# A change to a kernel

A Trainium2 kernel in raw Bass. Each change is traced through the code before it is run; then its result is given, and at the end why.

## The inputs

From the reference program:

~~~python
kernel_name = 'mk_adaln_d1_jaxref_r8_4af303'
_drawn_inputs = setup_inputs
def setup_inputs(seed: int=0):
    np.random.seed(seed)
    _w = jnp.asarray
    def _L0_attn_setup():
        import jax, jax.numpy as jnp
        import numpy as np
        D = 128
        H = 16
        HD = D // H
        EPS = 1e-06
        def _rmsnorm(x, w):
            xf = x.astype(jnp.float32)
            var = jnp.mean(xf * xf, axis=-1, keepdims=True)
            return (w * (xf * jax.lax.rsqrt(var + EPS))).astype(x.dtype)
        key = jax.random.key(seed)
        ks = jax.random.split(key, 10)
        B, N = (2, 256)
        s = 0.02
        return {'x': jax.random.normal(ks[0], (B, N, D), jnp.float32), 'Wq': jax.random.normal(ks[1], (D, D + H), jnp.float32) * s, 'bq': jnp.zeros((D + H,), jnp.float32), 'Wk': jax.random.normal(ks[2], (D, D), jnp.float32) * s, 'bk': jnp.zeros((D,), jnp.float32), 'Wv': jax.random.normal(ks[3], (D, D), jnp.float32) * s, 'bv': jnp.zeros((D,), jnp.float32), 'Wo': jax.random.normal(ks[4], (D, D), jnp.float32) * s, 'bo': jnp.zeros((D,), jnp.float32), 'qn_w': jnp.ones((HD,), jnp.float32), 'kn_w': jnp.ones((HD,), jnp.float32)}
    _L0_attn_in = _L0_attn_setup()
    def _L0_ffn_setup():
        import jax, jax.numpy as jnp
        import numpy as np
        TOP_K = 2
        key = jax.random.key(seed)
        k1, k2, k3 = jax.random.split(key, 3)
        B, S, H, E, D = (4, 128, 128, 32, 128)
        x = jax.random.normal(k1, (B, S, H), dtype=jnp.float32)
        router_w = jax.random.normal(k2, (E, H), dtype=jnp.float32) * (1.0 / np.sqrt(H))
        bound = float(np.sqrt(6.0 / ((1.0 + 0.01 ** 2) * H)))
        expert_weights = jax.random.uniform(k3, (E, H, D), dtype=jnp.float32, minval=-bound, maxval=bound)
        return {'x': x, 'router_w': router_w, 'expert_weights': expert_weights}
    _L0_ffn_in = _L0_ffn_setup()
    _L0_c = _w((lambda *s: np.random.randn(*s).astype(np.float32) * 0.05)(32, 128))
    _L0_wmod = _w((lambda *s: np.random.randn(*s).astype(np.float32) * 0.05)(128, 6 * 128) * 128 ** (-0.5))
    _d = {'L0_attn_x': _L0_attn_in['x'], 'L0_attn_Wq': _L0_attn_in['Wq'], 'L0_attn_bq': _L0_attn_in['bq'], 'L0_attn_Wk': _L0_attn_in['Wk'], 'L0_attn_bk': _L0_attn_in['bk'], 'L0_attn_Wv': _L0_attn_in['Wv'], 'L0_attn_bv': _L0_attn_in['bv'], 'L0_attn_Wo': _L0_attn_in['Wo'], 'L0_attn_bo': _L0_attn_in['bo'], 'L0_attn_qn_w': _L0_attn_in['qn_w'], 'L0_attn_kn_w': _L0_attn_in['kn_w'], 'L0_ffn_router_w': _L0_ffn_in['router_w'], 'L0_ffn_expert_weights': _L0_ffn_in['expert_weights'], 'L0_c': _L0_c, 'L0_wmod': _L0_wmod}
    _x0 = _d['L0_attn_x']
    _d['L0_attn_x'] = jax.random.normal(jax.random.fold_in(jax.random.key(seed), 1), (32, 256, 128), dtype=_x0.dtype)
    del _x0
    return _d
def setup_inputs(seed=0):
    import zlib
    import numpy as np
    out = dict(_drawn_inputs(seed))
    spreads = {'L0_attn_bq': (0.0, 0.8),
     'L0_attn_bk': (0.0, 2.0),
     'L0_attn_bv': (0.0, 0.8),
     'L0_attn_bo': (0.0, 0.3),
     'L0_attn_qn_w': (1.0, 0.6),
     'L0_attn_kn_w': (1.0, 0.6)}
    factors = {'L0_attn_Wq': 8.0, 'L0_attn_Wk': 8.0, 'L0_attn_Wv': 8.0, 'L0_attn_Wo': 8.0}
    for name, (base, spread) in spreads.items():
        noise = np.random.default_rng([zlib.crc32(name.encode()), seed]).standard_normal(out[name].shape)
        drawn = base * np.exp(spread * noise) if base else spread * noise
        out[name] = jnp.asarray(drawn.astype(out[name].dtype))
    for name, factor in factors.items():
        out[name] = (out[name] * factor).astype(out[name].dtype)
    return out
~~~

## The kernel

This version passes the check below. Parts that the changes do not touch are left out, as marked.

~~~python
import numpy as np
import concourse.bass as bass
import concourse.mybir as mybir
F32 = mybir.dt.float32
BF16 = mybir.dt.bfloat16
I32 = mybir.dt.int32
U32 = mybir.dt.uint32
ALU = mybir.AluOpType
ACT = mybir.ActivationFunctionType
AX = mybir.AxisListType
P = 128
NB, NT = 32, 256
TB = NT // P
H, HD = 16, 8
E, TOPK = 32, 2
# ... lines 16 to 25 left out
UG = 4
PS = 2
XB = 4
YB = 4
FB = 4
# ... lines 31 to 33 left out
TABLE_STEPS = 10
# ... lines 35 to 47 left out
CHUNKS = [Chunk(c) for c in range(len(CUTS) - 1)]
INNER, LAST = CHUNKS[:-1], CHUNKS[-1]
PIECES = sum(k.pieces for k in INNER)
GROUPS_T = LAST.pieces
# ... lines 52 to 63 left out
def combined_in(s):
    for k in INNER:
        n = k.lo + s - (k.end + 1)
        if k.lo <= n < k.hi:
            return n
    return None
# ... lines 70 to 72 left out
DEPTH = 9
LAG = 5
DRAIN = NB + 3
BANK = {"hT": 0, "qkv0": 1, "qkv1": 0, "qkT": 0, "mT": 1, "o20": 1, "o21": 0, "onT": 0, "wo": 0, "h2T": 1, "lg": 0, "rank": 1, "tab": 1}
GA, GABO, SB, CB, GB, MODS = range(6)
def build(nc, x, Wq, bq, Wk, bk, Wv, bv, Wo, bo, qn_w, kn_w, router_w, expert_w, c_in, wmod, out):
# ... lines 79 to 88 left out
    with ctx:
# ... lines 90 to 203 left out
        xsT = [sb(f"xsT{i}", [P, UG * P]) for i in range(XB)]
# ... lines 205 to 221 left out
        in_bank = [t[:].rearrange("p a b -> p (a b)") for t in st_ps] + [o_ps[:]]
# ... lines 223 to 276 left out
        xt_ld = [sem(f"xt_ld{i}") for i in range(XB)]
        xsT_ps, xsT_d, ye_ps, ye_d = sem("xsT_ps"), sem("xsT_d"), sem("ye_ps"), sem("ye_d")
# ... lines 279 to 281 left out
        yg_ld = [sem(f"yg_ld{i}") for i in range(FB)]
        f_ld = [sem(f"f_ld{i}") for i in range(FB)]
        mix_d, of_d = sem("mix_d"), sem("of_d")
        out_st = [sem(f"out_st{i}") for i in range(FB)]
# ... lines 286 to 289 left out
        def wait(eng, s, n):
            if isinstance(n, int) and n <= 0:
                return
            eng.wait_ge(s, n)
# ... lines 294 to 305 left out
        def of_norms(task):
            def call(ahead, b4):
                if ahead is not None or b4 is not None:
                    task(*norm_stage(ahead, b4), ahead, b4)
            return call
        def of_batch(task):
            def call(b, *which):
                if b is not None:
                    task(b, *which)
            return call
        def past_first(task, b):
            if b is not None and not (isinstance(b.n, int) and b.n == 0):
                task(b)
        def run(step):
            for s, *batches in steps():
                step(s, *batches)
# ... lines 322 to 328 left out
        def _(sp):
# ... lines 330 to 337 left out
            def load_x(dst, s, b):
                sp.dma_start(dst, x[b].rearrange("(p t) f -> p t f", t=TB) if isinstance(b, int)
                             else x[bass.ds(b, 1)].rearrange("o (p t) f -> (o p) t f", t=TB)).then_inc(s, 16)
            def mod_rows(dst, s, b, lo, n):
                row = mod_d[b, lo * P:(lo + n) * P] if isinstance(b, int) else \
# ... lines 343 to 349 left out
            def load_bias(b):
                if isinstance(b.n, int) and b.n == 0:
                    sp.wait_ge(bias_st, 16)
                wait(sp, qkv_d, TB * (b.n - 1))
                row = bias_d[b.n] if isinstance(b.n, int) else bias_d[bass.ds(b.n, 1)].rearrange("o f -> (o f)")
                sp.dma_start(bias_p[:, b.par], row.partition_broadcast(P)).then_inc(bp_ld[b.par], 16)
            @of_batch
            def load_x_out(b):
                if isinstance(b.n, int) and b.n == 0:
# ... lines 359 to 363 left out
            def store_x1(b):
                wait(sp, x1_done, b.n + 1)
                dst = x1_d[b.n] if isinstance(b.n, int) else x1_d[bass.ds(b.n, 1)].rearrange("o t f -> (o t) f")
                sp.dma_start(dst.rearrange("(p t) f -> p t f", t=TB), x1[:, b.par]).then_inc(x1_st[b.par], 16)
            @of_batch
            def store_parts(b):
# ... lines 370 to 381 left out
            def load_heads(b, j):
                if isinstance(b.n, int) and b.n == 0:
# ... lines 384 to 403 left out
            def rows_complete(chunk):
                for i in range(2):
                    sp.wait_ge(scat[i], 16 * TOPK * TB * chunk.hi // 2)
                sp.wait_ge(lead_st[chunk.set], 16 * lead_stores[chunk.set])
                sp.wait_ge(table_d, chunk.c + 1)
            def load_pieces(s):
                if pieces_of(s) is None:
                    return
                chunk, first = pieces_of(s)
                if s == chunk.start:
                    rows_complete(chunk)
                wait(sp, xsT_ps, pieces_until(s - 1))
                rows = unit_values(mybir.EngineType.SP, chunk, first * UG, PS * UG, ROWS_E - UR)
                for k in range(PS * UG):
                    sp.dma_start(xs_sb[:, s % 2, k, :], xs_d[chunk.set][bass.ds(rows[k], UR), :]).then_inc(xs_ld[s % 2], 16)
            def store_pieces(s):
                if pieces_of(s) is None:
                    return
                chunk, first = pieces_of(s)
                sp.wait_ge(ye_d, pieces_until(s + 1))
                sp.dma_start(ys_d[chunk.c][first * UG * UR:(first + PS) * UG * UR, :].rearrange("(u p) f -> p u f", p=P),
                             ys_sb[:, s % 2]).then_inc(ys_st[s % 2], 16)
            def final_loads(b):
                sp.wait_ge(x1_st[b % 2], 16 * (b // 2 + 1))
                wait(sp, of_d, b - (FB - 1))
                sp.dma_start(x1_f[:, b % FB], x1_d[b].rearrange("(p t) f -> p t f", t=TB)).then_inc(f_ld[b % FB], 16)
                mod_rows(gb_f[:, b % FB], f_ld[b % FB], b, GB, 1)
            def final_store(b):
                sp.wait_ge(of_d, b + 1)
                sp.dma_start(out[b].rearrange("(p t) f -> p t f", t=TB), of[:, b % FB]).then_inc(out_st[b % FB], 16)
            def step(s, ahead, b0, b1, b2, b3, b4, b5, b6, b7, b8):
                load_bias(b0)
# ... lines 436 to 451 stand in the diff
                    sp.dma_start(xs_tail[:, i, k, :], xs_d[LAST.set][bass.ds(rows[k], UR), :]).then_inc(xt_ld[i], 16)
            store_pieces(NB + DEPTH - 2)
            rows_complete(LAST)
            sp.wait_ge(xsT_ps, PIECES)
            b = combined_in(NB + DEPTH - 4) + 1
            for g in range(GROUPS_T):
# ... lines 458 to 469 stand in the diff
            for n in range(b, NB):
                final_store(n)
                if n + FB < NB:
                    final_loads(n + FB)
            for i in range(FB):
                sp.wait_ge(out_st[i], 16 * NB // FB)
        @block.gpsimd
        def _(gp):
# ... lines 478 to 510 left out
            def scale_wqkv(b):
                if isinstance(b.n, int) and b.n == 0:
# ... lines 513 to 518 left out
                if isinstance(b.n, int) and b.n == 0:
# ... lines 520 to 554 left out
            def x_plus_bias(b):
                wait(gp, xo_ld[b.par], 32 * (b.nth + 1))
                wait(gp, x1_done, b.n)
                gp.nop(nofuse=True)
                nc.gpsimd.tensor_tensor(xga[:], x_o[:, b.par], mod_o[:, b.par, 1:2, :].broadcast_to([P, TB, P]),
                                        ALU.add).then_inc(xga_d, 1)
            @of_batch
            def scale_wo(b):
                wait(gp, xo_ld[b.par], 32 * (b.nth + 1))
                wait(gp, wo_ps, b.n - 1)
                gp.nop(nofuse=True)
                nc.gpsimd.tensor_tensor(wo_b[:, b.par], wo[:], mod_o[:, b.par, 0, :], ALU.mult).then_inc(wob_d, 1)
            @of_batch
            def scale_ln2(b):
                wait(gp, xh2_d, b.n + 1)
                wait(gp, h2_d, b.n)
                gp.nop(nofuse=True)
                nc.gpsimd.tensor_tensor(h2a[:], xh2[:], mod_o[:, b.par, 3:4, :].broadcast_to([P, TB, P]),
                                        ALU.mult).then_inc(h2a_d, 1)
            @of_batch
            def shift_ln2(b):
                wait(gp, h2a_d, b.n + 1)
                wait(gp, scat[b.par], 64 * b.nth)
                gp.nop(nofuse=True)
                nc.gpsimd.tensor_tensor(h2[:, b.par], h2a[:], mod_o[:, b.par, 2:3, :].broadcast_to([P, TB, P]),
                                        ALU.add).then_inc(h2_d, 1)
            @of_batch
            def less_largest(b):
                wait(gp, top_d, b.n + 1)
                wait(gp, elg_d, b.n)
                gp.nop(nofuse=True)
                nc.gpsimd.tensor_tensor(dlg[:, :, 0:E], lg[:], top[:, :, 0:1].broadcast_to([P, TB, E]), ALU.subtract).then_inc(dlg_d, 1)
                nc.gpsimd.tensor_tensor(dlg[:, :, E:E + TOPK], top[:, :, 0:TOPK], top[:, :, 0:1].broadcast_to([P, TB, TOPK]),
                                ALU.subtract).then_inc(dlg_d, 1)
            @of_batch
            def chosen(b):
                wait(gp, oh_d, b.n + 1)
                wait(gp, rank_ps, b.n)
                gp.nop(nofuse=True)
                nc.gpsimd.tensor_tensor(mask[:], oh[:, 0], oh[:, 1], ALU.add).then_inc(mask_d, 1)
            @of_batch
            def chosen_ranks(b):
# ... lines 597 to 600 left out
                nc.gpsimd.tensor_tensor(ohr[:].rearrange("p j t e -> p j (t e)"), oh[:].rearrange("p j t e -> p j (t e)"),
                                rk[:].rearrange("p t e -> p (t e)").unsqueeze(1).broadcast_to([P, TOPK, TB * E]),
                                ALU.mult).then_inc(ohr_d, 1)
            @of_batch
            def keep_index(b):
                wait(gp, topi_d, b.n + 1)
                gp.nop(nofuse=True)
                nc.gpsimd.tensor_copy(idx_all[:, bass.ts(b.n, TOPK * TB)].rearrange("p (j t) -> p j t", t=TB),
                                      topi[:, :, 0:TOPK].rearrange("p t j -> p j t")).then_inc(idxa_d, 1)
            @of_batch
            def keep_weights(b):
                wait(gp, rsum_d, b.n + 1)
                gp.nop(nofuse=True)
                nc.gpsimd.tensor_tensor(p_all[:, bass.ts(b.n, TOPK * TB)].rearrange("p (j t) -> p j t", t=TB),
                                        elg[:, :, E:E + TOPK].rearrange("p t j -> p j t"),
                                        rsum[:].unsqueeze(1).broadcast_to([P, TOPK, TB]), ALU.mult).then_inc(p_d, 1)
            @of_batch
            def keep_slot(b):
                wait(gp, slot_d, b.n + 1)
                gp.nop(nofuse=True)
                nc.gpsimd.tensor_copy(slot_all[:, bass.ts(b.n, TOPK * TB)], slot[:, b.par]).then_inc(slota_d, 1)
            @of_batch
            def scatter(b, k):
                chunk = chunk_of(b.n)
                if chunk.c >= SETS and b.n == chunk.lo and k == 0:
                    gp.wait_ge(xsT_ps, pieces_until(CHUNKS[chunk.c - SETS].end))
# ... lines 627 to 630 left out
            def gather(n, ks):
                chunk = chunk_of(n)
                if n == chunk.lo and ks[0] == 0:
                    gp.wait_ge(look, 4 * (chunk.c + 1))
                    if chunk is LAST:
                        for i in range(YB):
                            gp.wait_ge(yt_st[i], 16 * GROUPS_T // YB)
# ... lines 638 to 640 left out
                if ks[0] == 0:
                    wait(gp, mix_d, MIX * (n - FB) + 2 * TB)
                gp.nop(nofuse=True)
                for k in ks:
                    pair = n * TOPK * TB + k
                    nc.gpsimd.indirect_dma_start(
                        yg[:, n % FB, k, :], None, ys_d[chunk.c],
                        bass.IndirectOffsetOnAxis(ap=gidx[:, pair:pair + 1], axis=0)).then_inc(yg_ld[n % FB], 16)
# ... lines 649 to 657 stand in the diff
                scale_wo(b4)
                low_part(b1)
                keep_slot(b7)
                scale_wqkv(b0)
                gather_in(s, 2)
                chosen(b6)
                scale_ln2(b5)
                keep_index(b6)
                chosen_ranks(b6)
                shift_ln2(b5)
                max_lead(b2)
                max_lead_wide(b2)
                max_rest(b2)
                gather_in(s, 3)
                scatter(b6, 0)
# ... lines 673 to 683 stand in the diff
        @block.scalar
        def _(act):
            act.preload_act_table_set("natural_log_exp_and_others")
            act.wait_ge(c_ld, 16)
            nc.scalar.activation(sc[:], c_sb[:], ACT.Exp, scale=-1.0).then_inc(s_exp, 1)
            for dst, src in (
                (wqkv[:, 2 * P:3 * P], Wv), (wqkv[:, 3 * P:QKVG], Wq[:, P:P + H]),
                (bqkv[:, 2 * P:3 * P], bv.partition_broadcast(NB)), (bqkv[:, 3 * P:QKVG], bq[P:P + H].partition_broadcast(NB)),
# ... lines 692 to 698 left out
            nc.scalar.activation(cT[:], misc[0][:, 0:NB], ACT.Copy).then_inc(cT_done, 1)
# ... lines 700 to 716 left out
            def norms_log(k, part, ahead, b4):
                log_var(k, mv[:, part, 1], 1.0, 0, mv_d, lnv[:, part], lnv_d)
            @of_norms
            def norms_seed(k, part, ahead, b4):
                rsqrt_seed(k, lnv[:, part], lnv_d, y[:, part], y_d)
# ... lines 722 to 727 left out
            def h1_transposed(b):
                wait(act, hT_ps, b.n + 1)
                wait(act, qkv_ps, TB * b.n)
                nc.scalar.activation(hT[:], misc[BANK["hT"]][:, 0:NT], ACT.Copy).then_inc(hT_d, 1)
# ... lines 732 to 743 left out
            norms_log(Batch(0, 0, 0), None)
            norms_seed(Batch(0, 0, 0), None)
            act.wait_ge(saT_ps, 1)
            nc.scalar.activation(saT[:], misc[1][:, 0:NB], ACT.Copy).then_inc(saT_d, 1)
            nc.scalar.activation(caT[:], misc[1][:, NB:2 * NB], ACT.Copy, bias=1.0).then_inc(caT_d, 1)
# ... lines 749 to 752 left out
            nc.scalar.activation(rwT[:], misc[0][:, 0:E], ACT.Copy).then_inc(rwT_done, 1)
# ... lines 754 to 760 left out
            def gate_exp(b):
# ... lines 762 to 766 left out
                elif b.n < 8 * SETS:
                    zero_leads(b.n // 8, 4 * (b.n % 8), 4)
            @of_batch
            def high_part(b):
                wait(act, qkT_ps, b.n + 1)
                wait(act, parts_st, 64 * b.n)
                for k in range(2):
                    nc.scalar.activation(parts[:, k, 0], misc[BANK["qkT"]][:, k * NT:(k + 1) * NT], ACT.Copy,
                                         scale=w_col[:, k:k + 1]).then_inc(hi_d, 1)
            @of_batch
            def middle_part(b):
                wait(act, rest_d, b.n + 1)
                wait(act, parts_st, 64 * b.n)
                nc.scalar.activation(parts[:, :, 1], rest[:], ACT.Copy).then_inc(mid_d, 1)
            @of_batch
            def max_rows(b):
                wait(act, mT_ps, b.n + 1)
                wait(act, mrow_ld, 16 * b.n)
                nc.scalar.activation(mrows[:], misc[BANK["mT"]][0:2 * H, 0:NT], ACT.Copy).then_inc(mrows_d, 1)
# ... lines 786 to 791 left out
            def out_transposed(b, g):
                wait(act, pv_d, GROUPS * b.n + g + 1)
                wait(act, o2_ps, TB * b.n)
                nc.scalar.activation(oT[:, g, :], o_ps[:, 0:NT], ACT.Copy).then_inc(oT_d, 1)
            @of_batch
            def on_transposed(b):
                wait(act, onT_ps, b.n + 1)
                wait(act, wo_ps, b.n)
                nc.scalar.activation(onT[:], misc[BANK["onT"]][:, 0:NT], ACT.Copy).then_inc(onT_d, 1)
            @of_batch
            def ln2_normalise(b):
                wait(act, shift_d, b.n + LAG + 1)
                wait(act, h2a_d, b.n)
                normalise(x1[:, b.par], TB, xh2, xh2_d)
            @of_batch
            def h2_transposed(b):
                wait(act, h2T_ps, b.n + 1)
                wait(act, lg_ps, b.n)
                nc.scalar.activation(h2T[:], misc[BANK["h2T"]][:, 0:NT], ACT.Copy).then_inc(h2T_d, 1)
            @of_batch
            def router_exp(b):
                wait(act, dlg_d, 2 * (b.n + 1))
                wait(act, esum_d, b.n)
                wait(act, p_d, b.n)
                nc.scalar.activation(elg[:], dlg[:], ACT.Exp).then_inc(elg_d, 1)
            def rows_in(s, i):
                if pieces_of(s) is None:
                    return
                g = pieces_until(s) + i
                act.wait_ge(xsT_ps, g + 1)
                wait(act, ye_ps, g - 1)
                nc.scalar.activation(xsT[g % 2][:], in_stage(s, g), ACT.Copy).then_inc(xsT_d, 1)
            def rows_back(s, i):
                if pieces_of(s) is None:
                    return
                g = pieces_until(s) + i
                act.wait_ge(ye_ps, g + 1)
                wait(act, ys_st[s % 2], 16 * stores_until(s, s % 2))
                nc.scalar.activation(ys_sb[:, s % 2, i * UG:(i + 1) * UG].rearrange("p k f -> p (k f)"), out_stage(s, g),
                                     ACT.Copy).then_inc(ye_d, 1)
            def attention_step(s, ahead, b0, b1, b2, b3, b4, b5, b6, b7, b8):
                exp_head(b3, 2)
                exp_head(b3, 3)
                high_part(b1)
# ... lines 836 to 838 left out
                middle_part(b1)
# ... lines 840 to 842 left out
                past_first(ln1_normalise, b0)
                rows_in(s, 0)
                ln2_normalise(b5)
# ... lines 846 to 848 left out
                on_transposed(b4)
                exp_head(b3, 10)
                past_first(h1_transposed, b0)
# ... lines 852 to 859 left out
                squares(b0)
                exp_head(b3, 15)
                out_transposed(b3, 2)
                rms_log(b0)
                norms_log(ahead, b4)
                h2_transposed(b5)
                rms_seed(b0)
                norms_seed(ahead, b4)
                router_exp(b7)
                out_transposed(b3, 3)
                exp_head(b2, 0)
                exp_head(b2, 1)
# ... lines 872 to 887 stand in the diff
                else:
                    drain_step(s, *batches)
            run(step)
            act.wait_ge(table_d, LAST.c + 1)
            for i in range(2):
                act.wait_ge(ys_st[i], 16 * stores_until(INNER[-1].end, i))
            def results(g):
                act.wait_ge(ye_ps, PIECES + g + 1)
                wait(act, yt_st[g % YB], 16 * (g // YB))
                nc.scalar.activation(ys_tail[:, g % YB].rearrange("p k f -> p (k f)"), out_bank[g % XB], ACT.Copy).then_inc(ye_d, 1)
            def store_group(g):
# ... lines 899 to 905 stand in the diff
        def _(dve):
            v = nc.vector
            v.memset(eps[:, 0:1], LN_EPS).then_inc(dve_const, 1)
            v.memset(eps[:, 1:2], RMS_EPS).then_inc(dve_const, 1)
            dve.wait_ge(s_exp, 1)
            v.tensor_scalar(sgn[:], sc[:], 1.0, None, ALU.add).then_inc(s_e1, 1)
            dve.wait_ge(s_e1, 1)
            v.reciprocal(mag[:], sgn[:]).then_inc(s_e1, 1)
# ... lines 914 to 925 left out
            def norms_stats(k, part, ahead, b4):
                if ahead is not None:
                    wait(dve, xp_ld[ahead.par], 16 * (ahead.nth + 1))
                    for t in range(TB):
                        ins = v.bn_stats(st[:, t], x_p[:, ahead.par, t])
                if b4 is not None:
# ... lines 932 to 936 left out
            def norms_aggregate(k, part, ahead, b4):
                wait(dve, st_d, k + 1)
                dve.nop(nofuse=True)
                for t in range(part.start, part.stop):
                    ins = v.bn_aggr(mv[:, t], st[:, t])
                ins.then_inc(mv_d, 1)
            @of_norms
            def norms_newton_a(k, part, ahead, b4):
                newton_a(k, y[:, part], -0.5, y_d, n1[:, part], n1_d)
            @of_norms
            def norms_newton_b(k, part, ahead, b4):
                newton_b(k, mv[:, part, 1], LN_EPS, n1[:, part], n1_d, n1b[:, part], n1b_d)
            @of_norms
            def norms_newton_c(k, part, ahead, b4):
                if ahead is not None:
                    wait(dve, xh1_d, ahead.n)
                if b4 is not None:
                    wait(dve, xh2_d, b4.n)
                newton_c(k, y[:, part], n1b[:, part], n1b_d, rstd[:, part], rstd_d)
            @of_norms
            def norms_shift(k, part, ahead, b4):
                wait(dve, rstd_d, k + 1)
                v.scalar_tensor_tensor(shift[:, part], mv[:, part, 0], -1.0, rstd[:, part], ALU.mult, ALU.mult).then_inc(shift_d, 1)
            first = Batch(0, 0, 0)
            norms_stats(first, None)
            norms_aggregate(first, None)
# ... lines 963 to 967 left out
            norms_newton_a(first, None)
            norms_newton_b(first, None)
            norms_newton_c(first, None)
            norms_shift(first, None)
# ... lines 972 to 1033 left out
            def heads_out(qc):
                return misc[BANK[f"o2{qc}"]][:].rearrange("p (h w) -> p h w", w=VW)
            @of_batch
            def denominator(b, qc):
                wait(dve, eg_d, b.n + 1)
                wait(dve, o2_ps, TB * b.n + qc + 1)
                v.scalar_tensor_tensor(den[:, qc], eg[:, b.par, qc], 1.0, heads_out(qc)[:, :, HD], ALU.add,
                                       ALU.mult).then_inc(den_d, 1)
            @of_batch
            def factor(b, qc):
                wait(dve, den_d, TB * b.n + qc + 1)
                v.reciprocal(fac[:, qc], den[:, qc]).then_inc(fac_d, 1)
            @of_batch
            def gated_out(b, qc):
                wait(dve, fac_d, TB * b.n + qc + 1)
                wait(dve, onT_ps, b.n)
                v.tensor_tensor(on[:, qc].rearrange("p (h d) -> p h d", d=HD), heads_out(qc)[:, :, 0:HD],
                                fac[:, qc].unsqueeze(2).broadcast_to([P, H, HD]), ALU.mult).then_inc(on_d, 1)
            @of_batch
            def residual(b):
                wait(dve, xga_d, b.n + 1)
                wait(dve, xh2_d, b.n - 1)
                wait(dve, x1_st[b.par], 16 * b.nth)
                wait(dve, wo_ps, b.n + 1)
                v.tensor_tensor(x1[:, b.par], misc[BANK["wo"]][:, 0:NT].rearrange("p (t f) -> p t f", f=P), xga[:],
                                ALU.add).then_inc(x1_done, 1)
            @of_batch
            def logits_out(b):
                wait(dve, lg_ps, b.n + 1)
                wait(dve, dlg_d, 2 * b.n)
                v.tensor_copy(lg[:].rearrange("p t e -> p (t e)"), misc[BANK["lg"]][:, 0:TB * E]).then_inc(lg_d, 1)
            @of_batch
            def top_logits(b):
                wait(dve, lg_d, b.n + 1)
                dve.nop(nofuse=True)
                for t in range(TB):
                    ins = v.max(top[:, t], lg[:, t])
                ins.then_inc(top_d, 1)
            @of_batch
            def top_experts(b):
                wait(dve, top_d, b.n + 1)
                wait(dve, idxa_d, b.n)
                dve.nop(nofuse=True)
                for t in range(TB):
                    ins = v.max_index(topi[:, t], top[:, t], lg[:, t])
                ins.then_inc(topi_d, 1)
            @of_batch
            def one_hot(b):
                wait(dve, topi_d, b.n + 1)
                wait(dve, mask_d, b.n)
                wait(dve, ohr_d, b.n)
                v.tensor_tensor(oh[:], iota_e[:].unsqueeze(1).unsqueeze(1).broadcast_to([P, TOPK, TB, E]),
                                topi[:, :, 0:TOPK].rearrange("p t j -> p j t").unsqueeze(3).broadcast_to([P, TOPK, TB, E]),
                                ALU.is_equal).then_inc(oh_d, 1)
            @of_batch
            def router_sum(b):
                wait(dve, elg_d, b.n + 1)
                v.tensor_reduce(esum[:], elg[:, :, 0:E], AX.X, ALU.add).then_inc(esum_d, 1)
            @of_batch
            def router_inverse(b):
                wait(dve, esum_d, b.n + 1)
                wait(dve, p_d, b.n)
                v.reciprocal(rsum[:], esum[:]).then_inc(rsum_d, 1)
# ... lines 1097 to 1100 left out
            def ranks(b):
                wait(dve, rank_ps, b.n + 1)
                wait(dve, ohr_d, b.n)
                wait(dve, carry_d, b.n)
                v.tensor_tensor(rk[:], misc[BANK["rank"]][:, 0:TB * E].rearrange("p (t e) -> p t e", e=E),
                                counted(b).unsqueeze(1).broadcast_to([P, TB, E]), ALU.add).then_inc(rk_d, 1)
            @of_batch
            def add_counts(b):
                wait(dve, rk_d, b.n + 1)
                v.tensor_tensor(carry[:, chunk_of(b.n).par], misc[BANK["rank"]][:, TB * E:(TB + 1) * E], counted(b),
                                ALU.add).then_inc(carry_d, 1)
            @of_batch
            def slot_number(b):
                wait(dve, ohr_d, b.n + 1)
                wait(dve, slota_d, b.n - 1)
                wait(dve, scat[b.par], 64 * b.nth)
                with nc.allow_low_precision(reason="slot numbers are whole and below 2**24"):
                    v.tensor_reduce(slot[:, b.par].rearrange("p (j t) -> p j t", t=TB), ohr[:], AX.X, ALU.add).then_inc(slot_d, 1)
            def unit_table(chunk, k):
                def done(ins):
                    ins.then_inc(tab, 1)
                count, first = carry[:, chunk.par], ufirst[:, chunk.par]
# ... lines 1123 to 1125 left out
                wait(dve, tab, TABLE_STEPS * chunk.c + k)
                if k == 0:
                    done(v.tensor_scalar(ucount[:], count, 1.0 / UR, 0.5 - 0.5 / UR, ALU.mult, ALU.add))
                elif k == 1:
                    done(v.tensor_tensor(nunit[:], ucount[:], unit0[:], ALU.subtract))
                elif k == 2:
                    done(v.tensor_tensor_scan(uend[:], ones_f[:, 0:E], nunit[:], 0.0, ALU.mult, ALU.add))
                elif k == 3:
                    done(v.tensor_tensor(ubeg[:], uend[:], nunit[:], ALU.subtract))
                elif k == 4:
                    done(v.scalar_tensor_tensor(first, uend[:], -float(UR), count, ALU.mult, ALU.add))
                elif k == 5:
                    done(v.tensor_scalar(uge[:], ubeg[:], iota_p[:, 0:1], None, ALU.is_le))
                elif k == 6:
                    done(v.scalar_tensor_tensor(uin[:], uend[:], iota_p[:, 0:1], uge[:], ALU.is_gt, ALU.mult))
                elif k == 7:
                    v.scalar_tensor_tensor(usel[:, 0], first, past_pad[:, chunk.c:chunk.c + 1], uin[:], ALU.add, ALU.mult)
                    done(v.tensor_tensor(usel[:, 1], iota_c[:], uin[:], ALU.mult))
                elif k == 8:
# ... lines 1145 to 1147 left out
            def table_in(s, k):
                for chunk in INNER:
                    if s == chunk.hi + 6:
                        unit_table(chunk, k)
            def table_out(s):
                for chunk in CHUNKS:
                    if s == chunk.hi + 6:
                        dve.wait_ge(tab_ps, chunk.c + 1)
                        v.tensor_copy(table[0:1, chunk.par, :], misc[BANK["tab"]][0:1, 0:2 * P]).then_inc(table_d, 1)
            def look_up(chunk, k):
                n = TOPK * TB * (chunk.hi - chunk.lo)
                pairs = slice(TOPK * TB * chunk.lo, TOPK * TB * chunk.hi)
# ... lines 1160 to 1166 left out
                elif k == 1:
                    v.tensor_tensor(ohd[:, 0:n], ohd[:, 0:n], ufirst[:, chunk.par].unsqueeze(1).broadcast_to([P, n, E]),
                                    ALU.mult).then_inc(look, 1)
                elif k == 2:
# ... lines 1171 to 1173 left out
            def look_up_in(s):
                for chunk in INNER:
                    if 0 <= s - (chunk.end - 4) < 4:
                        look_up(chunk, s - (chunk.end - 4))
            def combine(b):
                i = b % FB
                wait(dve, p_d, b + 1)
                wait(dve, yg_ld[i], 64 * (b // FB + 1))
                wait(dve, f_ld[i], 32 * (b // FB + 1))
                for t in range(TB):
                    pair = b * (TOPK * TB) + t
                    v.tensor_scalar(yw[:, t], yg[:, i, t], p_all[:, pair:pair + 1], None, ALU.mult).then_inc(mix_d, 1)
                for t in range(TB):
                    pair = b * (TOPK * TB) + TB + t
                    wait(dve, mix_d, MIX * b + t + 1)
                    v.scalar_tensor_tensor(yc[:, t], yg[:, i, TB + t], p_all[:, pair:pair + 1], yw[:, t],
                                           ALU.mult, ALU.add).then_inc(mix_d, 1)
                wait(dve, mix_d, MIX * b + 2 * TB)
                v.tensor_tensor(yb[:], yc[:], gb_f[:, i].unsqueeze(1).broadcast_to([P, TB, P]), ALU.mult).then_inc(mix_d, 1)
# ... lines 1193 to 1199 stand in the diff
                table_in(s, 0)
                max_head(b2, 6)
                table_in(s, 1)
                rest_part(b1)
                max_head(b2, 7)
                table_in(s, 2)
                denominator(b4, 0)
                max_head(b2, 8)
                table_in(s, 3)
                top_experts(b6)
                denominator(b4, 1)
                factor(b4, 0)
# ... lines 1212 to 1215 left out
                factor(b4, 1)
                gated_out(b4, 0)
                gated_out(b4, 1)
                one_hot(b6)
# ... lines 1220 to 1225 left out
                ranks(b6)
                max_head(b2, 14)
                table_in(s, 9)
                add_counts(b6)
                max_head(b2, 15)
                residual(b4)
                router_sum(b8)
# ... lines 1233 to 1241 stand in the diff
                square_sums(b0)
                look_up_in(s)
                if combined_in(s - 1) is not None:
                    combine(combined_in(s - 1))
                max_head(b1, 0)
                max_head(b1, 1)
                rms_newton_a(b0)
                norms_newton_a(ahead, b4)
                rms_newton_b(b0)
                norms_newton_b(ahead, b4)
                norms_newton_c(ahead, b4)
                rms_newton_c(b0)
                norms_shift(ahead, b4)
                max_head(b1, 2)
# ... lines 1256 to 1276 stand in the diff
            pe.wait_ge(gp_const, 4)
            pe.wait_ge(s_sc, 1)
            t_.transpose(misc[0][:, 0:NB], sc[:], ident[0:NB, 0:NB]).then_inc(cT_ps, 1)
            pe.wait_ge(cT_done, 1)
            pe.wait_ge(wm_ld, 16)
            for k in range(2):
                last = t_.matmul(misc[1][:, k * NB:(k + 1) * NB], wm[:, k * P:(k + 1) * P], cT[:], start=True, stop=True)
# ... lines 1284 to 1300 left out
            def take(item, b):
                bank = BANK[item]
                if free[bank] is not None:
# ... lines 1304 to 1329 left out
            def scores_q(b, h):
# ... lines 1331 to 1334 left out
                for qc in range(TB):
                    last = t_.matmul(mx_ps[h % 2][:, qc], q_aug[b.par][0:MROW, h, qc * P:(qc + 1) * P],
# ... lines 1337 to 1339 left out
            def transpose_max(b):
                wait(pe, msplit_d, b.n + 1)
                bank = take("mT", b)
                for qc in range(TB):
                    last = t_.transpose(bank[0:2 * H, qc * P:(qc + 1) * P], msplit[:, qc].rearrange("p a h -> p (a h)"), ident[:])
                last.then_inc(mT_ps, 1)
            @of_batch
            def scores_k(b, h):
                if isinstance(b.n, int) and b.n == 0 and h == 0:
# ... lines 1349 to 1352 left out
                if isinstance(b.n, int) and b.n == 0 and h == 0:
# ... lines 1354 to 1374 left out
            def transpose_out(b, qc):
                wait(pe, oT_d, GROUPS * (b.n + 1))
                bank = take(f"o2{qc}", b)
                for g in range(GROUPS):
                    last = t_.transpose(bank[:, g * P:(g + 1) * P], oT[:, g, qc * P:(qc + 1) * P], ident[:])
                last.then_inc(o2_ps, 1)
            @of_batch
            def transpose_on(b):
                wait(pe, on_d, TB * (b.n + 1))
                bank = take("onT", b)
                for qc in range(TB):
                    last = t_.transpose(bank[:, qc * P:(qc + 1) * P], on[:, qc], ident[:])
                last.then_inc(onT_ps, 1)
            @of_batch
            def project_out(b):
                wait(pe, onT_d, b.n + 1)
                wait(pe, wob_d, b.n + 1)
                bank = take("wo", b)
                for qc in range(TB):
                    last = t_.matmul(bank[:, qc * P:(qc + 1) * P], onT[:, qc * P:(qc + 1) * P], wo_b[:, b.par], start=True, stop=True)
                last.then_inc(wo_ps, 1)
            @of_batch
            def transpose_h2(b):
                wait(pe, h2_d, b.n + 1)
                bank = take("h2T", b)
                for t in range(TB):
                    last = t_.transpose(bank[:, t * P:(t + 1) * P], h2[:, b.par, t], ident[:])
                last.then_inc(h2T_ps, 1)
            @of_batch
            def logits(b):
                wait(pe, h2T_d, b.n + 1)
                bank = take("lg", b)
                for t in range(TB):
                    last = t_.matmul(bank[:, t * E:(t + 1) * E], h2T[:, t * P:(t + 1) * P], rwT[:], start=True, stop=True)
                last.then_inc(lg_ps, 1)
            @of_batch
            def count_before(b):
# ... lines 1412 to 1420 left out
            def table_turned(s):
                for chunk in CHUNKS:
                    if s == chunk.hi + 6:
                        pe.wait_ge(tab, TABLE_STEPS * (chunk.c + 1))
# ... lines 1425 to 1428 left out
            def expert_rows(s, i):
                if pieces_of(s) is None:
                    return
                chunk, first = pieces_of(s)
# ... lines 1433 to 1438 left out
                if s < DRAIN:
                    pe.wait_ge(oT_d, GROUPS * (s - 3) + i + 1)
                    wait(pe, ye_d, g)
                else:
                    pe.wait_ge(exp_d, H * NB)
                    wait(pe, xsT_d, g - 2)
# ... lines 1445 to 1447 left out
                last.then_inc(xsT_ps, 1)
            def expert_out(s, i):
                if pieces_of(s) is None:
                    return
                chunk, first = pieces_of(s)
                g = pieces_until(s) + i
                columns = unit_values(mybir.EngineType.PE, chunk, P + (first + i) * UG, UG, (E - 1) * P)
                pe.wait_ge(xsT_d, g + 1)
                if s < DRAIN:
# ... lines 1457 to 1461 left out
                for k in range(UG):
                    last = t_.matmul(out_stage(s, g)[:, k * P:(k + 1) * P], xsT[g % 2][:, k * P:(k + 1) * P],
                                     we[:, bass.ds(columns[k], P)], start=True, stop=True)
                last.then_inc(ye_ps, 1)
            def stage_emptied(b, g):
# ... lines 1467 to 1469 left out
                elif pieces_of(s) is not None and g < 3:
                    pe.wait_ge(xsT_d, pieces_until(s) + g)
            def attention_step(s, ahead, b0, b1, b2, b3, b4, b5, b6, b7, b8):
                scores_k(b3, 3)
                scores_q(b2, 5)
                transpose_qk(b1)
# ... lines 1476 to 1495 left out
                count_before(b6)
                scores_q(b2, 13)
                scores_k(b3, 11)
                past_first(transpose_h1, b0)
# ... lines 1500 to 1503 left out
                project_out(b4)
                scores_k(b3, 13)
                project(b0, 0)
                scores_k(b3, 14)
                expert_rows(s, 1)
                project(b0, 1)
# ... lines 1510 to 1512 left out
                scores_q(b1, 0)
                transpose_h2(b5)
                scores_q(b1, 1)
                probs_v(b3, 3)
                scores_q(b1, 2)
                scores_q(b1, 3)
                scores_k(b2, 0)
                logits(b5)
                scores_k(b2, 1)
                scores_k(b2, 2)
                table_turned(s)
                scores_q(b1, 4)
                transpose_out(b3, 0)
            def drain_step(s, ahead, b0, b1, b2, b3, b4, b5, b6, b7, b8):
# ... lines 1527 to 1542 stand in the diff
                else:
                    drain_step(s, *batches)
            run(step)
            pe.wait_ge(table_d, LAST.c + 1)
            pe.wait_ge(ye_d, PIECES)
            def group_in(g):
                pe.wait_ge(xt_ld[g % XB], 16 * UG * (g // XB + 1))
                wait(pe, xsT_d, PIECES + g - (XB - 1))
                pe.nop(nofuse=True)
                for k in range(UG):
                    last = t_.transpose(in_bank[g % XB][:, k * P:(k + 1) * P], xs_tail[:, g % XB, k, :], ident[:])
                last.then_inc(xsT_ps, 1)
            def group_out(g, cols):
                pe.wait_ge(xsT_d, PIECES + g + 1)
                wait(pe, ye_d, PIECES + g - (XB - 1))
                pe.nop(nofuse=True)
                for k in range(UG):
                    last = t_.matmul(out_bank[g % XB][:, k * P:(k + 1) * P], xsT[g % XB][:, k * P:(k + 1) * P],
                                     we[:, bass.ds(cols[k], P)], start=True, stop=True)
                last.then_inc(ye_ps, 1)
            group_in(0)
            for g in range(GROUPS_T):
                cols = unit_values(mybir.EngineType.PE, LAST, P + UG * g, UG, (E - 1) * P)
                if g + 1 < GROUPS_T:
# ... lines 1567 to 1583 left out
~~~

## The check

Each version is built for the chip and then run in the instruction-level simulator with its race detector on. The run must end, and the outputs must be finite and agree with the reference within bounds. A version can fail by a data race, a semaphore race, a deadlock, NaN or inf, wrong values, a read of memory that it has not written, or a refusal by the build. The simulator fills memory that was never written with NaN and refuses most reads of bytes that still belong to an earlier tile. The race detector takes semaphore waits and drains, with what follows from them, as order. Queue order serves between TensorE's matmuls and transposes, except in the row-tile case below; on another engine it does not order a compute instruction's write after an earlier compute instruction's read, whatever the distance. It also counts as data races, when nothing orders them, two engines on one PSUM bank and 32-partition quadrant, reads included; two matmuls from different row tiles of one tiling mode into one bank and quadrant; and two Pool instructions in which different Q7 cores both read or both write the same 16 partitions, the cores being counted from each operand's start partition. A wait on an engine's compute instruction covers its earlier compute instructions. Most reads of SBUF or PSUM bytes last written under another tensor's name are refused, padding included.

## Change 1, to the kernel above

~~~diff
--- before.py
+++ after.py
@@ -436,16 +436,16 @@
                 load_x_norm(ahead)
                 load_heads(b2, 1)
                 load_x_out(b4)
-                store_pieces(s - 1)
+                load_pieces(s + 1)
+                store_parts(b1)
                 if combined_in(s - 2) is not None:
                     final_store(combined_in(s - 2))
                 if combined_in(s) is not None:
                     final_loads(combined_in(s))
-                load_pieces(s + 1)
-                store_parts(b1)
                 load_heads(b1, 0)
                 load_max_rows(b2)
                 store_x1(b4)
+                store_pieces(s - 1)
             run(step)
             def load_group(rows, i):
                 for k in range(UG):
@@ -458,12 +458,12 @@
                 wait(sp, xsT_ps, PIECES + g - (XB - 1))
                 rows = unit_values(mybir.EngineType.SP, LAST, UG * g, UG, ROWS_E - UR)
                 load_group(rows, g % XB)
-                if g == XB - 1:
+                if g == 1:
                     final_store(b)
                     for n in range(combined_in(NB + DEPTH - 2) + 1, b + FB + 1):
                         final_loads(n)
                     b += 1
-                elif g > XB and g % 3 == 1:
+                elif g % 2 == 1 and b + FB < NB:
                     final_store(b)
                     final_loads(b + FB)
                     b += 1
@@ -649,9 +649,8 @@
             def gather_in(s, *ks):
                 if combined_in(s) is not None:
                     gather(combined_in(s), ks)
-            def step(s, ahead, b0, b1, b2, b3, b4, b5, b6, b7, b8):
-                if b7 is not None and not (isinstance(b7.n, int) and b7.n == NB - 1):
-                    scatter(b7, 3)
+            def attention_step(s, ahead, b0, b1, b2, b3, b4, b5, b6, b7, b8):
+                scatter(b7, 3)
                 copy_v(b2)
                 gather_in(s, 0, 1)
                 x_plus_bias(b4)
@@ -673,11 +672,32 @@
                 scatter(b6, 1)
                 keep_weights(b8)
                 scatter(b6, 2)
-                if b6 is not None and isinstance(b6.n, int) and b6.n == NB - 1:
-                    scatter(b6, 3)
                 less_largest(b6)
                 norm_qk(b0, 0)
                 norm_qk(b0, 1)
+            def drain_step(s, ahead, b0, b1, b2, b3, b4, b5, b6, b7, b8):
+                if s == DRAIN:
+                    scatter(b7, 3)
+                x_plus_bias(b4)
+                scale_wo(b4)
+                keep_slot(b7)
+                keep_weights(b8)
+                gather_in(s, 0)
+                chosen(b6)
+                keep_index(b6)
+                scale_ln2(b5)
+                shift_ln2(b5)
+                chosen_ranks(b6)
+                less_largest(b6)
+                gather_in(s, 1)
+                for k in range(TOPK * TB):
+                    scatter(b6, k)
+                gather_in(s, 2, 3)
+            def step(s, *batches):
+                if s < DRAIN:
+                    attention_step(s, *batches)
+                else:
+                    drain_step(s, *batches)
             run(step)
             for n in range(combined_in(NB + DEPTH - 2) + 1, NB):
                 gather(n, range(TOPK * TB))
@@ -872,16 +892,16 @@
             def drain_step(s, ahead, b0, b1, b2, b3, b4, b5, b6, b7, b8):
                 if s == DRAIN:
                     rows_back(s - 1, 1)
+                ln2_normalise(b5)
+                router_exp(b7)
                 rows_in(s, 0)
                 rows_in(s, 1)
-                ln2_normalise(b5)
+                on_transposed(b4)
                 rows_back(s, 0)
-                on_transposed(b4)
+                h2_transposed(b5)
+                norms_log(ahead, b4)
+                norms_seed(ahead, b4)
                 rows_back(s, 1)
-                norms_log(ahead, b4)
-                h2_transposed(b5)
-                norms_seed(ahead, b4)
-                router_exp(b7)
             def step(s, *batches):
                 if s < DRAIN:
                     attention_step(s, *batches)
@@ -899,7 +919,14 @@
                 act.wait_ge(ye_d, PIECES + g + 1)
                 act.dma_start(ys_d[LAST.c][g * UG * UR:(g + 1) * UG * UR, :].rearrange("(u p) f -> p u f", p=P),
                               ys_tail[:, g % YB]).then_inc(yt_st[g % YB], 16)
+            def rows_out(g):
+                act.wait_ge(xsT_ps, PIECES + g + 1)
+                wait(act, ye_ps, PIECES + g - (XB - 1))
+                nc.scalar.activation(xsT[g % XB][:], in_bank[g % XB], ACT.Copy).then_inc(xsT_d, 1)
+            rows_out(0)
             for g in range(GROUPS_T):
+                if g + 1 < GROUPS_T:
+                    rows_out(g + 1)
                 results(g)
                 store_group(g)
         @block.vector
@@ -1193,7 +1220,7 @@
                 wait(dve, mix_d, MIX * (b + 1))
                 wait(dve, out_st[i], 16 * (b // FB))
                 v.tensor_tensor(of[:, i], yb[:], x1_f[:, i], ALU.add).then_inc(of_d, 1)
-            def step(s, ahead, b0, b1, b2, b3, b4, b5, b6, b7, b8):
+            def attention_step(s, ahead, b0, b1, b2, b3, b4, b5, b6, b7, b8):
                 max_head(b2, 4)
                 top_logits(b6)
                 max_head(b2, 5)
@@ -1233,9 +1260,6 @@
                 qkv_out(b0, 0)
                 router_inverse(b8)
                 slot_number(b6)
-                if b6 is not None and b6.n == NB - 1:
-                    for k in range(TABLE_STEPS):
-                        unit_table(LAST, k)
                 qkv_out(b0, 1)
                 norms_stats(ahead, b4)
                 norms_aggregate(ahead, b4)
@@ -1256,21 +1280,47 @@
                 max_head(b1, 3)
                 table_out(s)
                 logits_out(b5)
+            def drain_step(s, ahead, b0, b1, b2, b3, b4, b5, b6, b7, b8):
+                router_sum(b8)
+                top_logits(b6)
+                router_inverse(b8)
+                top_experts(b6)
+                one_hot(b6)
+                for qc in range(TB):
+                    denominator(b4, qc)
+                for qc in range(TB):
+                    factor(b4, qc)
+                for qc in range(TB):
+                    gated_out(b4, qc)
+                ranks(b6)
+                add_counts(b6)
+                slot_number(b6)
+                residual(b4)
+                if b6 is not None and b6.n == NB - 1:
+                    for k in range(TABLE_STEPS):
+                        unit_table(LAST, k)
+                norms_stats(ahead, b4)
+                norms_aggregate(ahead, b4)
+                norms_newton_a(ahead, b4)
+                norms_newton_b(ahead, b4)
+                norms_newton_c(ahead, b4)
+                norms_shift(ahead, b4)
+                logits_out(b5)
+                look_up_in(s)
+                if combined_in(s - 1) is not None:
+                    combine(combined_in(s - 1))
+                table_out(s)
+            def step(s, *batches):
+                if s < DRAIN:
+                    attention_step(s, *batches)
+                else:
+                    drain_step(s, *batches)
             run(step)
-            def rows_out(g):
-                dve.wait_ge(xsT_ps, PIECES + g + 1)
-                wait(dve, ye_ps, PIECES + g - (XB - 1))
-                v.tensor_copy(xsT[g % XB][:], in_bank[g % XB]).then_inc(xsT_d, 1)
-            b = combined_in(NB + DEPTH - 3) + 1
-            for g in range(GROUPS_T):
-                rows_out(g)
-                if g >= 4 and g % 3 == 1:
-                    combine(b)
-                    b += 1
-                elif g % 3 == 2 and g < 12:
-                    look_up(LAST, g // 3)
-            for n in range(b, NB):
-                combine(n)
+            first = combined_in(NB + DEPTH - 3) + 1
+            for b in range(first, NB):
+                combine(b)
+                if b - first < 4:
+                    look_up(LAST, b - first)
         @block.tensor
         def _(pe):
             t_ = nc.tensor
@@ -1527,16 +1577,16 @@
                 if s == DRAIN:
                     expert_out(s - 1, 1)
                 table_turned(s)
+                transpose_out(b4, 1)
                 expert_rows(s, 0)
                 expert_rows(s, 1)
-                transpose_out(b4, 1)
+                count_before(b6)
+                transpose_on(b4)
                 expert_out(s, 0)
-                transpose_on(b4)
-                count_before(b6)
+                transpose_h2(b5)
+                project_out(b4)
+                logits(b5)
                 expert_out(s, 1)
-                project_out(b4)
-                transpose_h2(b5)
-                logits(b5)
             def step(s, *batches):
                 if s < DRAIN:
                     attention_step(s, *batches)
~~~

### Trace

1. Hunks in order.
   - SP step: `load_pieces(s + 1)` and `store_parts(b1)` go ahead of the final stores and loads, and `store_pieces(s - 1)` goes last (xs_sb, ys_sb, ys_st).
   - SP tail: `final_store`/`final_loads` at g = 1 and every odd g (of_d, f_ld).
   - Pool: the step splits. The drain step scatters all four k of b6 in its own step (scat), and `scatter(b7, 3)` remains only at s == DRAIN.
   - ACT drain: reordered.
   - ACT tail: `rows_out` arrives from DVE (in_bank, xsT, xsT_d).
   - DVE: its own drain step. The tail becomes combine plus `look_up(LAST, ·)`.
   - PE drain: reordered (misc banks 0 and 1).

2. Step numbering. `GROUPS * (s - 3)` for b3 gives bk = s − k. DRAIN = 35, and the last step is NB + DEPTH − 2 = 39. At s = 35: b4 = 31, b5 = 30, b6 = 29, b7 = 28, b8 = 27, and b0 to b3 are None. So copy_v, low_part, scale_wqkv, the max_lead calls and norm_qk have no work in the drain. DVE lines 1212-1215 and 1220-1225 are left out, so what they issued cannot be compared.

3. SP step. Can moving `store_pieces(s - 1)` last starve anyone? Its wait is `ye_d, pieces_until(s)`, met by rows_back(s−1, 1), which ACT issues by step s. Its consumer is rows_back(s+1), two steps after the piece, waiting on `stores_until(s, s % 2)`. Ahead of it stands `store_x1(b4)`, waiting for residual of the same step, which does not need that store. Gathers of a chunk begin at s = end + 1 (`k.lo + s - (k.end + 1)`), after the store in step end. `load_pieces` waits for xsT_ps only up to pieces_until(s), plus rows_complete on a first step. combine in step s uses f_ld from SP step s−1, so delaying `final_loads(combined_in(s))` behind it closes no ring.

4. Scatter count. Is any scatter lost or doubled? In attention, b6 gets k = 0, 1, 2, and b7 gets 3 one step later. Batch 28 gets 0..2 at s = 34 and 3 at s = 35 under `if s == DRAIN`. Batches 29, 30 and 31 get all four at s = 35, 36, 37. Each batch has 4, so scat[i] ends at 16 · 64 = 1024, and `16 * TOPK * TB * chunk.hi // 2` = 1024.
   shift_ln2(30) waits for scat[0] at 64·15 = 960, the even batches through 28; scatter(28, 3) precedes it on Pool. shift_ln2(31) at s = 36 needs batch 29's scatters, issued in Pool step 35. The counts agree.

5. Cross-engine ring at s = 35.
   - PE: `transpose_out(b4, 1)` needs oT_d from ACT step 34. expert_rows needs exp_d and xsT_d g − 2. count_before(29) then needs mask_d.
   - DVE: router_sum(27) has elg_d 28 from ACT step 34. top_logits, top_experts and one_hot(29) use lg_d from step 34 and idxa_d 29.
   - Pool: x_plus_bias(31) needs x1_done 31 (step 34), scale_wo(31) wo_ps 30, keep_slot(28) slot_d 29, keep_weights(27) rsum_d 28. After that chosen(29) runs off oh_d.
   - ACT: router_exp(28) needs dlg_d 58 (Pool step 34), esum_d 28 and p_d 28. Both come from those early DVE and Pool instructions.
   - PE count_before also takes bank 1, last used by o20. gated_out(31, 0) frees it after both denominators, and both o2 transposes already precede count_before. So the swap with transpose_on makes no ring.

6. Continuing: ranks(29) and add_counts(29) follow rank_ps. chosen_ranks follows rk_d, and slot_number follows ohr_d. PE: transpose_on (on_d 64), expert_out(35, 0), transpose_h2(30). The last needs bank 1 after add_counts, and h2_d 31 from Pool shift_ln2, which depends on ACT ln2_normalise(30), first in the reordered part. project_out(31) needs onT_d, and ACT issues on_transposed before rows_back(35, 0). residual(31) then runs.
   norms_log is after h2_transposed on ACT and needs mv_d after residual; project_out already stands before logits, which needs h2T_d. DVE newton_a waits for norms_seed; logits_out(30) waits for dlg_d 60 from less_largest(29), whose elg_d 29 is router_exp(28). No instruction waits on one behind itself.

7. Later drain steps. s = 36: ln2_normalise(31) needs shift_d 37, which step 35 supplies. router_exp(29) needs p_d 29 and esum_d 29, from early Pool and DVE instructions of step 36. s = 37: unit_table(LAST, k) follows add_counts(31). s = 38: table_turned waits for tab, then table_out; keep_slot(31). s = 39: router_sum, router_inverse and keep_weights(31). Nothing is dropped.
   Per-bank PE order is unchanged: bank 0 has o21, onT, wo, lg; bank 1 has tab, rank, h2T. The body of `take` is partly left out.

8. Same-engine write after read in the DVE drain. esum: router_sum(b) follows elg_d b + 1, whose router_exp waited for `p_d, b.n`, hence for router_inverse(b−1). top and lg: one_hot's wait on topi_d covers top_experts, and dlg_d covers Pool. topi: top_experts(b) waits for top_d of a top_logits issued after one_hot(b−1). In consecutive combines, yb is rewritten after `mix_d, MIX * b + 2 * TB`, a wait on a later DVE instruction covering the older of_d addition. All ordered.

9. ACT tail. Could rows_out(0) overwrite xsT[0] still being read? `ye_ps, PIECES − 3` alone is too weak. But rows_back of the last inner piece waited on ACT for ye_ps = PIECES. Middle g = 5: ye_ps ≥ PIECES + 2 covers group 1, the last reader of xsT[1].
   xsT_d was raised by ACT rows_in and later DVE; now one engine raises it throughout. The copy is legal: ScalarE reads PSUM and writes SBUF, as the PSUM page of the Trainium skill states. DVE's tail touches no in_bank any more, and PE's `xsT_d, PIECES + g - (XB - 1)` orders bank reuse.

10. ACT/PE order. ACT: rows_out(0), then rows_out(g+1), results(g), store_group(g). PE: group_in(0), then under `if g + 1 < GROUPS_T` presumably the next group_in before group_out(g) (line left out). rows_out(g+1) needs ye_ps only up to group g − 3, so it never needs results(g). The last trip skips rows_out.

11. SP tail against combine. Let B = combined_in(38): SP's b = combined_in(37) + 1 = B if consecutive, DVE's first = B + 1. g = 1: store B (combined at step 39), then loads B+2..B+4; load B+4 needs of_d B + 1. g = 3: store B+1, load B+5. combine(B+4) needs store B, and combine(B+5) needs store B+1; both are issued by g = 3.
    Risk: gather of LAST.lo waits for every yt_st and for look; look's fourth part comes after combine(B+4). A ring appears only if B+4 ≥ LAST.lo, or if an odd-g store before the last group names a LAST batch. CUTS is left out. `8 * SETS` hints at chunks of 8, under which B is about 13 and LAST.lo 24. With 16 groups the latest blocking store is B+6 = 19. No printed line contradicts this.

12. Weighing. The drain counts, bank order and buffer reuse close. The riskiest new access is ACT's write of xsT in the tail, closed by `act.wait_ge(ye_ps, g + 1)` in rows_back. The remaining doubt is the hidden CUTS, where a wrong distance would show as a hang, and the hidden lines of `take`. The forecast is a pass.

Verdict before the run: it passes the check (chance of passing: 76 in 100).

### Result

The version passed the check. It also gave the right result on a Trainium2 chip.

## Why change 1 passed

A near version deadlocked:

~~~text
DeadlockException: Deadlock detected!
simulate(): machine quiescent with 7 timeline(s) still parked — deadlock:
  Core 0: DVE waits for PL, PL waits for ACT, ACT waits for DVE.
  Core 0: DVE is stuck at I-14855 (TensorCopy, kernel.py:1091): dlg_d (Sem199) is 58 and must be >= 60. PL I-6136 (TensorTensor, kernel.py:586) would add 1, but comes 1 instruction after I-6135, where PL is stuck; 5 more instructions would add to it.
  Core 0: PL is stuck at I-6135 (EventSemaphore, just before kernel.py:586): elg_d (Sem200) is 28 and must be >= 29. ACT I-10238 (Activation, kernel.py:836) would add 1, but comes 1 instruction after I-10237, where ACT is stuck; 3 more instructions would add to it.
[cut]
~~~

From that version to this one:

~~~diff
--- before.py
+++ after.py
@@ -682,4 +682,5 @@
                 scale_wo(b4)
                 keep_slot(b7)
+                keep_weights(b8)
                 gather_in(s, 0)
                 chosen(b6)
@@ -692,5 +693,4 @@
                 for k in range(TOPK * TB):
                     scatter(b6, k)
-                keep_weights(b8)
                 gather_in(s, 2, 3)
             def step(s, *batches):
@@ -894,4 +894,5 @@
                     rows_back(s - 1, 1)
                 ln2_normalise(b5)
+                router_exp(b7)
                 rows_in(s, 0)
                 rows_in(s, 1)
@@ -902,5 +903,4 @@
                 norms_seed(ahead, b4)
                 rows_back(s, 1)
-                router_exp(b7)
             def step(s, *batches):
                 if s < DRAIN:
@@ -1282,5 +1282,7 @@
                 logits_out(b5)
             def drain_step(s, ahead, b0, b1, b2, b3, b4, b5, b6, b7, b8):
+                router_sum(b8)
                 top_logits(b6)
+                router_inverse(b8)
                 top_experts(b6)
                 one_hot(b6)
@@ -1305,6 +1307,4 @@
                 norms_shift(ahead, b4)
                 logits_out(b5)
-                router_sum(b8)
-                router_inverse(b8)
                 look_up_in(s)
                 if combined_in(s - 1) is not None:
~~~

The near version broke in the router chain of the first drain step, s = 35, where four batches meet. On DVE `logits_out(b5)` for batch 30 waits for dlg_d 60. Pool's `less_largest(b6)` for batch 29 supplies that and waits for elg_d 29. ACT's `router_exp(b7)` for batch 28 supplies that and waits for esum_d 28 and p_d 28, which come from `router_sum(b8)` and `keep_weights(b8)` for batch 27.

In the near version `router_sum(b8)` stood behind `logits_out(b5)` on DVE, so the chain closed. The message shows DVE at dlg_d 58 of 60 and Pool at elg_d 28 of 29, with ACT waiting for DVE. The printed part does not name the ACT wait, but of the three semaphores that `router_exp` waits on only esum_d is raised by DVE, so it is `wait(act, esum_d, b.n)`. By the code, `keep_weights(b8)` behind `less_largest(b6)` on Pool closed a second ring through p_d.

Here `router_sum(b8)` opens the DVE step and needs only elg_d 28 from step 34. `router_inverse(b8)` precedes `logits_out(b5)`, and `keep_weights(b8)` precedes `less_largest(b6)`, so `router_exp(b7)` can run. The deciding rule comes from the code's waits and each queue's order: a producer must not stand behind an instruction that waits on it. Moving only one engine's lines was not run.

The trace in hindsight. The forecast was right. Steps 5 and 6 decided it. Step 5 took esum_d 28 and p_d 28 from the early DVE and Pool instructions, and step 6 followed dlg_d 60 to elg_d 29 and `router_exp(28)`, the chain in the near version's message. Step 12 nevertheless named the xsT write as the riskiest access.

Step 10 presumed a left-out PE line, and step 11 guessed chunks of 8 and 16 groups. The pass settles the hang doubts over the hidden CUTS and the hidden lines of `take`, for this configuration.

To carry over. When a pipelined step is reordered separately on several engines, follow each wait that guards a reused buffer back to its older-batch producer, and check that this producer does not stand behind the waiting chain on its own queue.
